# A change to a kernel

A Trainium2 kernel in raw Bass. Each change is traced through the code before it is run; then its result is given, and at the end why.

## The inputs

From the reference program:

~~~python
kernel_name = 'mk_seq_preln_d1_jaxref_r4_8b9ab8'
~~~

The reference program's inputs, by name, type and shape:

~~~text
L0_attn_x: float32 [2, 1024, 512]
L0_attn_Wq: float32 [512, 64]
L0_attn_Wk: float32 [512, 64]
L0_attn_Wv: float32 [512, 128]
L0_attn_Wo: float32 [128, 512]
L0_attn_Wb: float32 [512, 64]
L0_attn_bb: float32 [64]
L0_attn_Wd: float32 [512, 64]
L0_attn_bd: float32 [64]
L0_ffn_w1: float32 [1408, 512]
L0_ffn_w2: float32 [1408, 512]
L0_ffn_w3: float32 [512, 1408]
~~~

## The kernel

This version passes the check below. Parts that the changes do not touch are left out, as marked.

~~~python
import concourse.bass as bass
from concourse import mybir
from contextlib import ExitStack
class Steps:
    def __init__(self):
        self.n = 0
    def next(self):
        self.n += 1
        return self.n
def build_gated_delta_ternary_ffn(nc, x, Wq, Wk, Wv, Wo, Wb, bb, Wd, bd, w1, w2, w3, out):
    f32, f16, u32 = mybir.dt.float32, mybir.dt.float16, mybir.dt.uint32
    ALU, ACT, AX = mybir.AluOpType, mybir.ActivationFunctionType, mybir.AxisListType
    B, T, D = x.shape
    K, V, H = Wq.shape[1], Wv.shape[1], w1.shape[0]
    P = 128
# ... lines 16 to 18 left out
    NL = 7
# ... lines 20 to 35 left out
    assert B == 2 and 2 * K == P and V == P and DT == 4 and XS * D ** 0.5 < 65504 and XS_FAST * (8 * D) ** 0.5 < 65504 and HS * D < 65504 and 4 * HS_LAST * D < 65504
# ... lines 37 to 41 left out
    with ctx:
# ... lines 43 to 46 left out
        def sem(name):
            return ctx.enter_context(nc.semaphore(name))
# ... lines 49 to 58 left out
        X = sb("X", [P, NL, 2 * P])
# ... lines 60 to 77 left out
        mask = sb("mask", [P, NL, P // 2])
        sc = sb("sc", [P, B, P])
# ... lines 80 to 89 left out
        S = sb("S", [P, V])
# ... lines 91 to 111 left out
                  xn[:, 0, :, :].rearrange("p b d -> p (b d)").bitcast(f16)]
        split_N = [f.rearrange("p (n s d) -> p n s d", n=3, s=2) for f in flat_N]
        split_S = [f.rearrange("p (n s d) -> p n s d", n=4, s=2) for f in flat_S]
        T2, T3, T4 = (nat[1][:, n * H:(n + 1) * H].bitcast(f16).rearrange("p (t h) -> p t h", t=2) for n in range(3))
        T1 = w12T[:, DT:DT + 2, :]
        gate_w = [w12T[:, 2 * n:2 * n + 2, :] for n in range(2)]
        up_w = [w12T[:, DT + 2 * n:DT + 2 * n + 2, :] for n in range(2)]
        u2_kept = nat[1][:, 3 * H:3 * H + 2 * HP].rearrange("p (s n) -> p s n", s=2)
        u3_kept = nat[1][:, 3 * H + 2 * HP:3 * H + 3 * HP]
        scratch_front = [Scratch(w3T_flat[:, 8 * P * n:8 * P * (n + 1)]) for n in range(2)]
        scratch_late = [Scratch(w_nat[:, WN + at:WN + at + 8 * P]) for at in (XS_AT[2][1], T_END)]
        bank = [pb(f"ffn{n}") for n in range(3)]
        lev, oc, pd = pb("lev", n=1024), pb("oc", n=1024), pb("pd")
        pab = [lev[:, b * 512:(b + 1) * 512] for b in range(B)]
        pco = [oc[:, b * 512:(b + 1) * 512] for b in range(B)]
        own_at = oc[:, :].rearrange("p (b n) -> p b n", b=B)[:, :, 2 * P:2 * P + 1]
        gt_at = oc[:, :].rearrange("p (b n) -> p b n", b=B)[:, :, P:P + K]
        upd_at = lev[:, 0:P]
        xb_in = [[sem(f"x_in{c}_{b}") for b in range(B)] for c in range(C)]
        guess2_ready = sem("guess2_ready")
        var_ready, guess_ready = sem("var_ready"), sem("guess_ready")
        w_in = [[sem(f"w{n + 1}_load{h}") for h in range(2)] for n in range(3)]
        weights_in, wv_in, wo_in = sem("weights_in"), sem("wv_in"), sem("wo_in")
        bias_in = sem("bias_in")
        consts, filled, masks_made = sem("consts"), sem("filled"), sem("masks_made")
        resid_ready = sem("resid_ready")
        pool_steps, dve_steps, act_steps = sem("pool_steps"), sem("dve_steps"), sem("act_steps")
        stats_ready, rstd_ready = sem("stats_ready"), sem("rstd_ready")
        xn0_ready, xn1_ready = sem("xn0_ready"), sem("xn1_ready")
        steps_done = sem("steps_done")
        tile_T = sem("tile_T")
        xnT0_ready, xnT1_ready = sem("xnT0_ready"), sem("xnT1_ready")
        proj_done, v_done, v_stored = sem("proj_done"), sem("v_done"), sem("v_stored")
        z_copied, z_ready, beta_ready, u_ready = (sem("z_copied"), sem("z_ready"), sem("beta_ready"),
                                                  sem("u_ready"))
        stored = sem("stored")
        abs_done, abs_summed, sums_spread = sem("abs_done"), sem("abs_summed"), sem("sums_spread")
        ABS = (slice(0, 2), slice(2, 3))
        ABS_ACT, ABS_ACT_DONE = (3, 4, 2, 5, 6, 7, 8, 9), (6, 8)
        rounded12 = sem("rounded12")
        pool_rounded12, pool_rounded3 = sem("pool_rounded12"), sem("pool_rounded3")
        quantised12, quantised3 = sem("quantised12"), sem("quantised3")
        w12_in = [sem(f"w12_in{n}") for n in range(QS)]
        w3_in = [sem(f"w3_in{n}") for n in range(QS)]
        own_ready = sem("own_ready")
        factors_ready, chain_ready, levels_done = sem("factors_ready"), sem("chain_ready"), sem("levels_done")
        scores_ready, gt_ready, o_done = sem("scores_ready"), sem("gt_ready"), sem("o_done")
        state_ready, oT_ready, attn_done = sem("state_ready"), sem("oT_ready"), sem("attn_done")
        stats2_ready, rstd2_ready, xn2_ready = sem("stats2_ready"), sem("rstd2_ready"), sem("xn2_ready")
        xhi_ready, xlo0_ready, xlo1_ready = sem("xhi_ready"), sem("xlo0_ready"), sem("xlo1_ready")
        xT_in, xS_in = sem("xT_in"), sem("xS_in")
        gate_done, up_done = sem("gate_done"), sem("up_done")
        sig_ready, hid_ready, hi_ready, lo_ready = (sem("sig_ready"), sem("hid_ready"), sem("hi_ready"),
                                                    sem("lo_ready"))
        sums_ready, T_ready = sem("sums_ready"), sem("T_ready")
        m1_done, m2_done, m3_done, m4_done, m5_done, m6_done, m7_done = (sem(f"m{n}_done") for n in range(1, 8))
        seeded, u2_ready, u3_ready = sem("seeded"), sem("u2_ready"), sem("u3_ready")
        sig_a_ready, sig_b_ready, up_a_ready, up_b_ready = (sem("sig_a_ready"), sem("sig_b_ready"),
                                                            sem("up_a_ready"), sem("up_b_ready"))
        pool_hid = sem("pool_hid")
        d3_ready, d24_ready, dT_ready = sem("d3_ready"), sem("d24_ready"), sem("dT_ready")
        dhi_ready, dlo_ready = sem("dhi_ready"), sem("dlo_ready")
        dx_done, dy_done, dv_done, dz_done = sem("dx_done"), sem("dy_done"), sem("dv_done"), sem("dz_done")
        x_read, z_read = sem("x_read"), sem("z_read")
        down_done, y_ready, y_stored = sem("down_done"), sem("y_ready"), sem("y_stored")
        def steady(c):
            return c - len([q for q in QUICK if q < c])
        def kept(c, a, b):
            return store[:, c, a * P:b * P]
        def FG(c, l):
            if l == 0:
                return kept(c, 1, 3)
            return X_odd[:, l - 1, :] if c == 1 else X[:, l - 1, :]
        def F(c, l):
            return FG(c, l)[:, 0:P]
        def Gk(c, l):
            return FG(c, l)[:, P:2 * P]
        def halves(c):
            return xs_odd if c % 2 else xs
        def query_beta(c):
            return store[:, c, :].rearrange("p (a n) -> p a n", n=P)[:, 0:4:3, :]
        def key_decay(c):
            return kept(c, 1, 3).rearrange("p (a n) -> p a n", a=2)
        def half(b):
            return slice(b * K, (b + 1) * K)
        def second(ap, l):
            return ap.rearrange("p (n two h) -> p n two h", two=2, h=2 ** l)[:, :, 1, :]
        def level(ap, l):
            return ap.rearrange("p (n h) -> p n h", h=2 ** l)
        off = [0]
        for l in range(NL):
            off.append(off[-1] + P // 2 ** (l + 1))
        def tot_of(c, l):
            return tot[:, c % 2, off[l - 1]:off[l]]
# ... lines 206 to 219 left out
        def sums_at(which):
            return (lev, pd)[which][:, ABS[which]]
        UNITS = HT + DT
        PE_AFTER = {"levels": (2, 7), "o": (4, 9), "wo": (5, 10)}
        DVE_AFTER = {"chain0": (0, 5), "chain1": (0, 5), "masks": (2, 7), "state": (4, 9),
                     "resid": (5, 11), "norm2": (5, 11), "apply": (6, 12), "xlo": (7, 12)}
        ACT_AFTER = {"gt": (2, 7), "oT": (4, 9), "xhi": (7, 12)}
        POOL_AFTER = {"fetch": (0, 3), "norm2": (6, 11), "xlo": (7, 12)}
        SP_AFTER = {"turn": (7, 12)}
        DOWN = 2 * HT
        DVE_NEXT_FAST = {"chain0": (0, 5), "chain1": (0, 5), "masks": (2, 7), "state": (4, 8.5), "resid": (5, 11),
                         "norm2": (6, 11), "apply": (8, 12), "sums": (None, 12), "xlo": (9, 12), "xloS": (None, 12)}
        ACT_NEXT_FAST = {"gt": (2, 7), "oT": (4, 9), "xhiN": (8, 12), "xhiS": (9, 12)}
        POOL_NEXT_FAST = {"fetch": (0, 3), "norm2": (6, 11), "sums0": (7, None), "sums1": (7, None), "xlo": (7, None)}
        SP_NEXT_FAST = {"turn": (10, 12)}
        PE_FAST = {"levels": (0, 5), "o": (2, 8), "wo": (3, 9)}
        DVE_FAST = {"chain0": (-2, None), "chain1": (-2, None),
                    "chainA": (None, 2.5), "chainB": (None, 3), "chainC": (None, 3.5), "chainD": (None, 4),
                    "chainE": (None, 4.5), "masks0": (1.5, 6.5), "masks1": (1.5, 7), "masks2": (2, 7.5),
                    "masks3": (2.5, 8), "state": (3, 9), "resid0": (5, 10.5), "resid1": (5.5, 11),
                    "xlo": (DOWN, DOWN + 1), "xloS": (DOWN, DOWN + 1), "norm2a": (8.5, 11.5), "norm2b": (9, HT + 1),
                    "apply": (10, DOWN), "sums": (None, DOWN)}
        ACT_FAST = {"gt": (0, 6), "oT": (3, 9), "xhiN": (HT, HT + 2), "xhiS": (HT + 1, HT + 2)}
        POOL_FAST = {"fetch": (-1, 0), "sums0": (10, None), "sums1": (11, None), "norm2": (9, HT + 1)}
        SP_FAST = {"turn": (HT, HT + 1)}
        def placed(plain, next_fast, fast):
            at = {}
            for g in range(G - 1):
                for s, units in (fast if g in FAST else next_fast if g + 1 in FAST else plain).items():
                    for k, u in enumerate(units):
                        if u is not None:
                            key = (g, u) if u >= 0 else (g - 1, UNITS + u)
                            at.setdefault(key, []).append((s, 2 * g + 2 + k))
            return at
        PE_AT = placed(PE_AFTER, PE_AFTER, PE_FAST)
        DVE_AT = placed(DVE_AFTER, DVE_NEXT_FAST, DVE_FAST)
        ACT_AT = placed(ACT_AFTER, ACT_NEXT_FAST, ACT_FAST)
        POOL_AT = placed(POOL_AFTER, POOL_NEXT_FAST, POOL_FAST)
        SP_AT = placed(SP_AFTER, SP_NEXT_FAST, SP_FAST)
        W12_FRONT = 3
        W12_AT = {0: (3, 4), 1: (5, 6), 2: (7, 8), 3: (9, 10)}
        W3_AT = {4: (0, 1), 5: (2, 3), 6: (4, 5, 6), 7: (7, 8), 8: (9, 10)}
        R12_AT = {0: (7,), 1: (8,)}
        R12_POOL, R3_POOL = (9, 10), range(2 * DT)
        EXPS_AT = {11: (4,), 12: (5,), 13: (6,)}
        T_AT = {5: (3,), 6: (2,), 8: (4,), HT + 2: (1,)}
        GATES_AT = {12: (5,)}
        LATE_GATES = (1, 6)
        EARLY_POS = (4, 5)
        R3_CUT = (0, 5 * P, H)
        def tile(c, b):
            return x_sb[:, b, c, :]
        def xT(g):
            at = WN + g * XT
            return w_nat[:, at:at + XT].bitcast(f16).rearrange("p (s t n) -> p s t n", s=2, t=DT)
        def xT_tile(c, b):
            at = 2 * (c % 2) + b
            return xT(c // 2)[:, :, :, at * P:(at + 1) * P].rearrange("p s t n -> p (s t) n")
        def xn2(b):
            return xn2_flat[:, (1 - b) * D:(2 - b) * D]
        def xT_S(g):
            at = WN + XS_AT[g][0]
            return w_nat[:, at:at + 4 * 2 * HP].bitcast(f16).rearrange("p (n s t m) -> p n s t m", n=4, s=2, t=2)
        def xT_N(g):
            at = WN + XS_AT[g][1]
            return w_nat[:, at:at + 3 * 2 * HP].bitcast(f16).rearrange("p (n s t m) -> p n s t m", n=3, s=2, t=2)
        def A11(b):
            return xn2(b)[:, 0:HP]
        def A12(b):
            return xn2(b)[:, HP:D]
        def is_fast(c):
            return c // 2 in FAST
        def tokens_in(c):
            return 16 * sum(1 if is_fast(k) else B for k in range(c + 1))
        def sums_in(c):
            return 16 * len([k for k in range(c + 1) if is_fast(k)])
        def scale_of(c):
            return XS_FAST if is_fast(c) else XS
        def fast_n(g, u):
            return FAST.index(g) * HT + u
        def bank_a(u):
            return (bank[2], pd)[u % 2]
        def bank_c(u):
            return bank[u % 2]
        def hs(g):
            return HS_LAST if g == G - 1 else HS
        keep_at = ([xs[:, b, :, :].rearrange("p s d -> p (s d)").bitcast(f32) for b in range(B)]
                   + [w_nat[:, WN + at:WN + at + 512] for at in (XS_AT[2][1] + 640, XS_AT[2][1] + 640 + 512, T_END)])
        dsum = [f[:, 0:JD * HP].rearrange("p (j n) -> p j n", j=JD)
                for f in (x_all[:, :, :, :].rearrange("p a b d -> p (a b d)"),
                          x_all[:, :, :, :].rearrange("p a b d -> p (a b d)")[:, JD * HP:2 * JD * HP],
                          X[:, :, :].rearrange("p l n -> p (l n)"),
                          w_proj[:, :, :, :].rearrange("p a t n -> p (a t n)"))]
        dsplit = store[:, :, :].rearrange("p c n -> p (c n)").bitcast(f16)[:, 0:8 * JD * HP].rearrange(
            "p (n s j m) -> p n s j m", n=4, s=2, j=JD)
        DT1, DT2, DT3, DT4 = (w_nat[:, WN + at:WN + at + JD * P].bitcast(f16).rearrange("p (j n) -> p j n", j=JD)
# ... lines 316 to 340 left out
        def _(sp_):
# ... lines 342 to 355 left out
            for dst, w in ((wqk[:, :, 0:K], Wq), (wqk[:, :, K:2 * K], Wk), (wbd[:, :, 0:K], Wb),
                           (wbd[:, :, K:2 * K], Wd)):
# ... lines 358 to 434 left out
        def _(pool):
# ... lines 436 to 445 left out
            def make_masks(levels):
                pool.wait_ge(filled, 1)
# ... lines 448 to 470 left out
            def decay_logit(c):
                pool.wait_ge(z_copied, c + 1)
                pool.wait_ge(bias_in, 64)
                nc.gpsimd.tensor_scalar(scratch(c).z_pos, kept(c, 2, 3), bias[:, 1:2], 0.0, ALU.add, ALU.max)
            def gates(c):
                s = scratch(c)
                if c not in EARLY_POS:
                    decay_logit(c)
# ... lines 479 to 487 left out
            def fetch(c):
# ... lines 489 to 491 left out
                for l in range(NL):
# ... lines 493 to 495 left out
                    if l < NL - 1:
# ... lines 497 to 499 left out
                    if l < NL - 1:
# ... lines 501 to 527 left out
                if c > 1:
                    pool.wait_ge(xT_in, tokens_in(c - 2))
                if is_fast(c):
                    if is_fast(c - 2):
                        pool.wait_ge(xS_in, sums_in(c - 2))
                    pool.wait_ge(xhi_ready, B * c + 2)
                    for n in range(4):
                        done = nc.gpsimd.tensor_tensor(split_S[c % 2][:, n, 1, :], xsum[:, n, :],
                                                       split_S[c % 2][:, n, 0, :], ALU.subtract)
                    done.then_inc(xlo0_ready, 1)
                    return
                b = POOL_LO[c]
                pool.wait_ge(xhi_ready, B * c + b + 1)
                nc.gpsimd.tensor_tensor(halves(c)[:, b, 1, :], xn2(b), halves(c)[:, b, 0, :],
                                        ALU.subtract).then_inc((xlo0_ready, xlo1_ready)[b], 1)
            def sums0(c):
                pool.wait_ge(xn2_ready, B * c + 2)
                pool.wait_ge(xhi_ready, B * c)
                pool.wait_ge(xlo0_ready, c)
                pool.wait_ge(tile_T, 2 * C)
                nc.gpsimd.tensor_tensor(xsum[:, 2, :], A11(0), A11(1), ALU.subtract)
                link(nc.gpsimd.tensor_tensor(xsum[:, 0, :], A11(1), A12(1), ALU.add))
            def sums1(c):
                link(nc.gpsimd.tensor_tensor(xsum[:, 1, :], xsum[:, 0, :], A11(0), ALU.subtract))
                nc.gpsimd.tensor_tensor(xsum[:, 3, :], A12(0), xsum[:, 1, :], ALU.subtract).then_inc(sums_ready, 1)
            def hidden_b(g, u):
                n = fast_n(g, u)
                pool.wait_ge(hi_ready, g * HT + u - 1)
                pool.wait_ge(lo_ready, g * HT + u - 1)
                pool.wait_ge(sig_b_ready, n + 1)
                pool.wait_ge(up_b_ready, n + 1)
                if g == G - 1 and u > JD + 1:
                    pool.wait_ge(d24_ready, u - JD - 1)
                nc.gpsimd.tensor_tensor(hid_f32(g, u)[:, HP:2 * HP], sig[:, u % 2, HP:2 * HP], up[:, u % 2, HP:2 * HP],
                                        ALU.mult).then_inc(pool_hid, 1)
            def hidden_a(g, u):
                n = fast_n(g, u)
                pool.wait_ge(sig_a_ready, n + 1)
                pool.wait_ge(up_a_ready, n + 1)
                nc.gpsimd.tensor_tensor(hid_f32(g, u)[:, 0:HP], sig[:, u % 2, 0:HP], up[:, u % 2, 0:HP],
                                        ALU.mult).then_inc(pool_hid, 1)
                if g == G - 1 and u < JD:
                    pool.wait_ge(pool_hid, 2 * n + 2)
                    nc.gpsimd.tensor_tensor(dsum[2][:, u, :], hid_f32(g, u)[:, 0:HP], hid_f32(g, u)[:, HP:2 * HP],
                                            ALU.subtract).then_inc(d3_ready, 1)
            make_masks(range(3, NL))
            make_masks(range(0, 3))
            norm(2)
            gates(0)
            fetch(0)
            norm(4)
            gates(1)
            fetch(1)
            norm(5)
            norm(6)
            norm2(0)
            norm(7)
            xlo(0)
            xlo(1)
            gates(2)
            fetch(2)
            gates(3)
            for u in range(UNITS):
                if u == HT:
                    pool.wait_ge(quantised3, HT)
                    pool.wait_ge(quantised12, HT)
                    for c in EARLY_POS:
                        decay_logit(c)
                for s, c in POOL_AT.get((0, u), ()):
                    if s != "fetch" or c == 3:
                        attn(s, c)
                if u == 3:
                    pool.wait_ge(steps_done, 2)
                    for j in R12_POOL:
                        round12(j)
                    for k in R3_POOL:
                        round3(k)
            gates(4)
            fetch(4)
            gates(5)
            fetch(5)
            for g in FAST:
                for k in range(HT + 2):
                    if k > 1:
                        hidden_a(g, k - 2)
                    for s, c in POOL_AT.get((g, k), ()):
                        if (s, c) != ("fetch", 5):
                            attn(s, c)
                    if (g, k) == LATE_GATES:
                        gates(6)
                    if 1 <= k <= HT:
                        hidden_b(g, k - 1)
                for s, c in POOL_AT.get((g, UNITS - 1), ()):
                    attn(s, c)
                if g == 1:
                    gates(7)
        @block.scalar
        def _(act):
            st = Steps()
            def link(ins):
                ins.then_inc(act_steps, 1)
                act.wait_ge(act_steps, st.next())
            for b in range(B):
                nc.scalar.dma_start(bias[half(b), 0:1], bb.rearrange("(k o) -> k o", o=1)).then_inc(bias_in, 16)
                nc.scalar.dma_start(bias[half(b), 1:2], bd.rearrange("(k o) -> k o", o=1)).then_inc(bias_in, 16)
            nc.scalar.preload_act_table_set("natural_log_exp_and_others")
            def evacuate_T(c):
                act.wait_ge(tile_T, 2 * c + 1)
                if c > 1:
                    act.wait_ge(v_done, c - 1)
                nc.scalar.activation(turned(c)[:, :, 0, :], tiles(t_bank(c, 0)[:, :]), ACT.Copy
                                     ).then_inc(xnT0_ready, 1)
                if c in SPLIT_T:
                    return
                act.wait_ge(tile_T, 2 * c + 2)
                nc.scalar.activation(turned(c)[:, :, 1, :], tiles(t_bank(c, 1)[:, :]), ACT.Copy
# ... lines 644 to 655 left out
            def vcopy(c):
                act.wait_ge(v_done, c + 1)
                nc.scalar.activation(kept(c, 4, 6), pd[:, 0:B * V], ACT.Copy).then_inc(v_stored, 1)
# ... lines 659 to 664 left out
            def zcopy(c):
                act.wait_ge(proj_done, c + 1)
                z = z_bank(c)[:, :].rearrange("p (a b n) -> p a b n", a=2, b=B)
                for b in range(B):
                    nc.scalar.activation(query_beta(c)[half(b), :, :], z[0:K, :, b, :], ACT.Copy)
                    copied = nc.scalar.activation(key_decay(c)[half(b), :, :], z[K:2 * K, :, b, :], ACT.Copy)
                copied.then_inc(z_copied, 1)
            def exps(c):
                s = scratch(c)
                act.wait_ge(z_copied, c + 1)
                if c > 1:
                    act.wait_ge(stored, c - 1)
                nc.scalar.activation(s.z_abs, kept(c, 2, 3), ACT.Abs, bias=bias[:, 1:2])
                link(nc.scalar.activation(s.e_b, kept(c, 3, 4), ACT.Exp, scale=-1.0, bias=bias[:, 0:1]))
                link(nc.scalar.activation(s.e_d, s.z_abs, ACT.Exp, scale=-1.0))
                nc.scalar.activation(s.z_ln, s.e_d, ACT.Ln, bias=ones[:, 0:1]).then_inc(z_ready, 1)
            def absum(i):
                n, q = i // QU, i % QU
                act.wait_ge(w_in[n][q // 2], 16)
                k = ABS_ACT.index(i)
                if k > 1:
                    act.wait_ge(abs_done, k - 1)
                nc.scalar.activation((abs_out, abs_out3)[n // 2][k % 2], tiles(nat[n][:, q * SL:(q + 1) * SL]), ACT.Abs,
                                     accum_out=abs_part[:, n, q:q + 1]).then_inc(abs_done, 1)
            def sign12(j):
                if j in R12_POOL:
                    act.wait_ge(pool_rounded12, R12_POOL.index(j) + 1)
                else:
                    act.wait_ge(rounded12, j + 1)
                if j >= QS:
                    act.wait_ge(w12_in[j % QS], 16 * (j // QS))
                for n in range(2):
                    done = nc.scalar.activation(q12[:, j % QS, n, :], nat[n][:, j * D:(j + 1) * D], ACT.Sign,
                                                bias=unround[:, 0:1])
                done.then_inc(quantised12, 1)
            def sign3(j):
                act.wait_ge(pool_rounded3, DT if j < 5 else 2 * DT)
                if j == 0:
                    act.wait_ge(xT_in, 16 * B * 2)
                if j >= QS:
                    act.wait_ge(w3_in[j % QS], 16 * (j // QS))
                nc.scalar.activation(tiles(q3[:, j % QS, :]),
                                     nat[2].rearrange("p (t r) -> p t r", t=DT)[:, :, j * P:(j + 1) * P], ACT.Sign,
                                     bias=unround[:, 0:1]).then_inc(quantised3, 1)
            def attn(s, c):
                if s == "gt" and c < C - 1:
                    act.wait_ge(levels_done, c + 1)
                    nc.scalar.activation(GT[:, :].rearrange("p (b n) -> p b n", b=B), gt_at, ACT.Copy).then_inc(gt_ready, 1)
                if s == "oT":
                    act.wait_ge(o_done, c + 1)
                    if c > 0:
                        act.wait_ge(attn_done, c)
                    nc.scalar.activation(oT[:, :, :], oc[:, :].rearrange("p (b n) -> p b n", b=B)[:, :, 0:P],
                                         ACT.Copy).then_inc(oT_ready, 1)
                if s == "xhiN":
                    act.wait_ge(xT_in, tokens_in(c - 2))
                    act.wait_ge(xn2_ready, B * c + 2)
                    nc.scalar.activation(split_N[c % 2][:, :, 0, :],
                                         xn2_flat[:, HP:4 * HP].rearrange("p (n d) -> p n d", n=3), ACT.Copy
                                         ).then_inc(xhi_ready, 1)
                if s == "xhiS":
                    if c == 3:
                        for n in range(QS):
                            act.wait_ge(w3_in[n], 16 * len(range(n, HT, QS)))
                    act.wait_ge(xT_in, tokens_in(c - 2))
                    if is_fast(c - 2):
                        act.wait_ge(xS_in, sums_in(c - 2))
                    act.wait_ge(sums_ready, c - 2 * FAST[0] + 1)
                    nc.scalar.activation(split_S[c % 2][:, :, 0, :], xsum[:, :, :], ACT.Copy).then_inc(xhi_ready, 1)
                if s == "xhi":
                    if c > 1:
                        act.wait_ge(xT_in, tokens_in(c - 2))
                    if c == 1:
                        act.wait_ge(tile_T, 2 * 7)
                    if c == 3:
                        for n in range(QS):
                            act.wait_ge(w3_in[n], 16 * len(range(n, HT, QS)))
                    for b in range(B):
                        act.wait_ge(xn2_ready, B * c + b + 1)
                        nc.scalar.activation(halves(c)[:, b, 0, :], xn2(b), ACT.Copy).then_inc(xhi_ready, 1)
            act.wait_ge(filled, 1)
            act.wait_ge(consts, 1)
            guess(0)
            evacuate_T(0)
            guess(1)
            zcopy(0)
            evacuate_T(1)
            act.wait_ge(bias_in, 64)
            link(nc.scalar.activation(bias[:, 0:1], bias[:, 0:1], ACT.Copy, scale=-1.0))
            exps(0)
            apply(2)
            vcopy(0)
            guess(3)
            zcopy(1)
            evacuate_T(2)
# ... lines 760 to 766 left out
            attn("gt", 0)
# ... lines 768 to 774 left out
            attn("gt", 1)
# ... lines 776 to 801 left out
            def group(g):
                for u in range(UNITS):
# ... lines 804 to 809 left out
                    if 1 <= u <= HT:
# ... lines 811 to 813 left out
                        nc.scalar.activation(hid[:, 0, u - 1, :], hid32[:, (u - 1) % 2, :],
                                             ACT.Copy).then_inc(hi_ready, 1)
# ... lines 816 to 828 left out
            def seed(g, u):
# ... lines 830 to 835 left out
                nc.scalar.activation(bank_c(u)[:, 0:HP], bank_a(u)[:, 0:HP], ACT.Copy).then_inc(seeded, 1)
            def keep_u2(g, u):
# ... lines 838 to 841 left out
                nc.scalar.activation(u2_kept[:, u % 2, :], bank_a(u)[:, 0:HP], ACT.Copy, scale=hs(g) / XS_FAST
                                     ).then_inc(u2_ready, 1)
            def keep_u3(g, u):
# ... lines 845 to 848 left out
                nc.scalar.activation(u3_kept[:, :], bank_a(u)[:, 0:HP], ACT.Copy, scale=hs(g) / XS_FAST
# ... lines 850 to 864 left out
            def hidden_hi(g, u):
# ... lines 866 to 868 left out
                nc.scalar.activation(hid[:, 0, u, :], hid_f32(g, u), ACT.Copy).then_inc(hi_ready, 1)
            def down_hi_early():
                act.wait_ge(d24_ready, JD)
                nc.scalar.activation(dsplit[:, 1, 0, :, :], dsum[1], ACT.Copy).then_inc(dhi_ready, 1)
                nc.scalar.activation(dsplit[:, 0, 0, :, :], dsum[0], ACT.Copy).then_inc(dhi_ready, 1)
            def down_hi_late():
                act.wait_ge(d3_ready, JD)
                nc.scalar.activation(dsplit[:, 2, 0, :, :], dsum[2], ACT.Copy).then_inc(dhi_ready, 1)
                nc.scalar.activation(dsplit[:, 3, 0, :, :], dsum[3], ACT.Copy).then_inc(dhi_ready, 1)
# ... lines 878 to 915 left out
        def _(dve):
# ... lines 917 to 1006 left out
            def chain(c, levels):
                for l in levels:
# ... lines 1009 to 1013 left out
                    if l < NL - 1:
# ... lines 1015 to 1017 left out
            def attn(s, c):
                if s == "chain0":
                    dve.wait_ge(factors_ready, c + 1)
                    dve.wait_ge(stored, c + 1)
                    if c > 1:
                        dve.wait_ge(levels_done, c)
                    chain(c, range(0, 4))
                if s == "chain1":
                    chain(c, range(4, NL))
                if s == "chainA":
                    dve.wait_ge(factors_ready, c + 1)
                    dve.wait_ge(stored, c + 1)
                    dve.wait_ge(levels_done, c)
                    chain(c, (0,))
                if s == "chainB":
                    chain(c, (1, 2))
                if s == "chainC":
                    chain(c, (3,))
                if s == "chainD":
                    chain(c, (4, 5))
                if s == "chainE":
                    chain(c, (6,))
                if s == "norm2a":
                    dve.wait_ge(resid_ready, c + 1)
                    carry_wait()
                    nc.vector.bn_stats(stats2[:, c, 0, :], tile(c, 0))
                if s == "norm2b":
                    link(nc.vector.bn_stats(stats2[:, c, 1, :], tile(c, 1)))
                    carry_wait()
                    for b in range(B):
                        done = nc.vector.bn_aggr(mv2[:, c, b, :], stats2[:, c, b, :])
                    done.then_inc(stats2_ready, 1)
                if s == "sums":
                    dve.wait_ge(xn2_ready, B * c + 2)
                    dve.wait_ge(xhi_ready, B * c)
                    dve.wait_ge(xlo0_ready, c)
                    nc.vector.tensor_tensor(xsum[:, 2, :], A11(0), A11(1), ALU.subtract)
                    link(nc.vector.tensor_tensor(xsum[:, 0, :], A11(1), A12(1), ALU.add))
                    link(nc.vector.tensor_tensor(xsum[:, 1, :], xsum[:, 0, :], A11(0), ALU.subtract))
                    nc.vector.tensor_tensor(xsum[:, 3, :], A12(0), xsum[:, 1, :], ALU.subtract).then_inc(sums_ready, 1)
                if s == "xloS":
                    dve.wait_ge(xhi_ready, B * c + 2)
                    nc.vector.tensor_tensor(split_S[c % 2][:, :, 1, :], xsum[:, :, :], split_S[c % 2][:, :, 0, :],
                                            ALU.subtract).then_inc(xlo0_ready, 1)
                if s in ("masks", "masks0", "masks1", "masks2", "masks3"):
                    dve.wait_ge(levels_done, c + 1)
                    if c == 0:
                        dve.wait_ge(masks_made, 2)
                    else:
                        dve.wait_ge(o_done, c)
                    scores = lev[:, :].rearrange("p (b n) -> p b n", b=B)
                    for l in {"masks": range(NL), "masks0": (0, 1), "masks1": (2, 3), "masks2": (4, 5), "masks3": (6,)}[s]:
                        n, h = P // 2 ** (l + 1), 2 ** l
                        link(nc.vector.copy_predicated(
                            sc[:, :, :].rearrange("p b (n two h) -> p b n two h", two=2, h=h)[:, :, :, 1, :],
                            level(mask[:, l, :], l).unsqueeze(1).broadcast_to([P, B, n, h]).bitcast(u32),
                            scores[:, :, l * K:(l + 1) * K].rearrange("p b (n h) -> p b n h", h=h)))
                    if s in ("masks0", "masks1", "masks2"):
                        return
                    if c < C - 1:
                        dve.wait_ge(gt_ready, c + 1)
                    nc.vector.copy_predicated(
                        sc[:, :, :], ident[:, :].unsqueeze(1).broadcast_to([P, B, P]).bitcast(u32),
                        own_at.broadcast_to([P, B, P])).then_inc(scores_ready, 1)
                if s == "state" and c < C - 1:
                    dve.wait_ge(o_done, c + 1)
                    for b in range(B):
                        if c == 0:
                            done = nc.vector.tensor_copy(S[half(b), :], upd_at[half(b), :])
                        else:
                            done = nc.vector.scalar_tensor_tensor(
                                S[half(b), :], S[half(b), :], tot_of(c, NL)[half(b), :], upd_at[half(b), :],
                                ALU.mult, ALU.add)
                    done.then_inc(state_ready, 1)
                if s in ("resid", "resid0", "resid1"):
                    dve.wait_ge(attn_done, c + 1)
                    for b in {"resid": (0, 1), "resid0": (0,), "resid1": (1,)}[s]:
                        done = nc.vector.tensor_tensor(tile(c, b), tile(c, b), wo_bank(c, b)[:, :], ALU.add)
                    if s != "resid0":
                        done.then_inc(resid_ready, 1)
                if s == "norm2":
                    dve.wait_ge(resid_ready, c + 1)
                    statistics(c, stats2, mv2, stats2_ready)
                if s == "apply":
                    dve.wait_ge(rstd2_ready, c + 1)
                    if c > 0:
                        dve.wait_ge(xhi_ready, B * c)
                        if not is_fast(c):
                            dve.wait_ge(xlo0_ready, c)
                        dve.wait_ge(xlo1_ready, c)
                    for b in range(B):
                        nc.vector.tensor_scalar(xn2(b), tile(c, b), mv2[:, c, b, 0:1], rs2[:, c, b:b + 1],
                                                ALU.subtract, ALU.mult).then_inc(xn2_ready, 1)
                if s == "xlo" and is_fast(c):
                    dve.wait_ge(xT_in, tokens_in(c - 2))
                    dve.wait_ge(xhi_ready, B * c + 1)
                    nc.vector.tensor_tensor(split_N[c % 2][:, :, 1, :],
                                            xn2_flat[:, HP:4 * HP].rearrange("p (n d) -> p n d", n=3),
                                            split_N[c % 2][:, :, 0, :], ALU.subtract).then_inc(xlo1_ready, 1)
# ... lines 1117 to 1124 left out
            nc.vector.memset(sc[:, :, :], 0.0)
            nc.vector.memset(tmk[:, :, :], 1.0)
            nc.vector.memset(ones[:, :], 1.0).then_inc(filled, 1)
# ... lines 1128 to 1145 left out
            attn("masks", 0)
# ... lines 1147 to 1152 left out
            attn("masks", 1)
# ... lines 1154 to 1366 left out
        def _(pe):
# ... lines 1368 to 1376 left out
            def project_z(c):
                pe.wait_ge(xnT0_ready, c + 1)
                pe.wait_ge(xnT1_ready, c + 1)
                if c > 0:
                    pe.wait_ge(z_copied, c)
                for a, w in enumerate((wqk, wbd)):
                    for t in range(DT):
                        done = nc.tensor.matmul(z_bank(c)[:, a * 256:(a + 1) * 256], w[:, t, :],
                                                turned(c)[:, t, :, :], start=t == 0, stop=t == DT - 1)
                done.then_inc(proj_done, 1)
            def project_z_of(c, b):
                pe.wait_ge((xnT0_ready, xnT1_ready)[b], c + 1)
                if c > 0:
                    pe.wait_ge(z_copied, c)
                for a, w in enumerate((wqk, wbd)):
                    at = a * 256 + b * P
                    if c == 0 and b == 0:
                        pe.wait_ge(weights_in, 16 * 4)
                    for t in range(DT):
                        done = nc.tensor.matmul(z_bank(c)[:, at:at + P], w[:, t, :], turned(c)[:, t, b, :],
                                                start=t == 0, stop=t == DT - 1)
                if b == B - 1:
                    done.then_inc(proj_done, 1)
            def project_v(c, batches=range(B)):
                if c > 0:
                    pe.wait_ge(v_stored, c)
                for b in batches:
                    for t in range(DT):
                        done = nc.tensor.matmul(pd[:, b * V:(b + 1) * V], turned(c)[:, t, b, :], wv[:, t, :],
                                                start=t == 0, stop=t == DT - 1)
                if b == B - 1:
                    done.then_inc(v_done, 1)
            def spread(which):
                pe.wait_ge(abs_summed, which + 1)
                pe.wait_ge((resid_ready, v_stored)[which], (2, FRONT)[which])
                nc.tensor.matmul(sums_at(which), ones[:, :], abs_sum[:, ABS[which]], start=True, stop=True
                                 ).then_inc(sums_spread, 1)
            def attn(s, c):
                if s == "levels":
                    pe.wait_ge(chain_ready, c + 1)
                    if c > 0:
                        pe.wait_ge(state_ready, c)
                        pe.wait_ge(oT_ready, c)
                        if c > 1:
                            pe.wait_ge(resid_ready, c)
                    for l in range(NL - 1):
                        for a in range(2):
                            for b in range(B):
                                nc.tensor.matmul(pab[b][half(a), l * K + a * K // 2:l * K + (a + 1) * K // 2],
                                                 Gk(c, l)[half(b), half(a)],
                                                 second(F(c, l)[half(b), half(a)], l), start=True, stop=True)
                    for b in range(B):
                        nc.tensor.matmul(pab[b][half(0), (NL - 1) * K:NL * K], Gk(c, NL - 1)[half(b), half(0)],
                                         second(F(c, NL - 1)[half(b), :], NL - 1), start=True, stop=True)
                    pe.wait_ge(own_ready, c + 1)
                    for a in range(2):
                        for b in range(B):
                            done = nc.tensor.matmul(pco[b][half(a), 2 * P:2 * P + 1], own[half(b), c % 2, half(a)],
                                                    ones[half(b), 0:1], start=True, stop=True)
                    if c < C - 1:
                        for a in range(2):
                            for b in range(B):
                                done = nc.tensor.matmul(gt_at[half(a), b, :], Gk(c, NL)[half(b), half(a)],
                                                        ident[half(b), half(b)], start=True, stop=True)
                    if c > 0:
                        for a in range(2):
                            for b in range(B):
                                done = nc.tensor.matmul(pco[b][half(a), 0:P], S[half(b), half(a)], F(c, NL)[half(b), :],
                                                        start=True, stop=False)
                    done.then_inc(levels_done, 1)
                if s == "o":
                    pe.wait_ge(scores_ready, c + 1)
                    for b in range(B):
                        for a in range(2):
                            done = nc.tensor.matmul(pco[b][half(a), 0:P], kept(c, 4 + b, 5 + b)[:, half(a)],
                                                    sc[:, b, :], start=c == 0, stop=True)
                    if c < C - 1:
                        pe.wait_ge(gt_ready, c + 1)
                        for b in range(B):
                            done = nc.tensor.matmul(upd_at[half(b), :], GT[:, half(b)], kept(c, 4 + b, 5 + b),
                                                    start=True, stop=True)
                    done.then_inc(o_done, 1)
                if s == "wo":
                    pe.wait_ge(oT_ready, c + 1)
                    if c > 0:
                        pe.wait_ge(state_ready, min(c + 1, C - 1))
                    else:
                        pe.wait_ge(xnT0_ready, 5)
                        pe.wait_ge(xnT1_ready, 5)
                    for b in range(B):
                        done = nc.tensor.matmul(wo_bank(c, b)[:, :], oT[:, b, :], wo[:, :], start=True, stop=True)
                    done.then_inc(attn_done, 1)
            def turn(c):
                for b in range(B):
                    transposes(c, b)
            def keep_warm(count):
                for n in range(count):
                    at = n % 4 * 2 * P
                    nc.tensor.matmul(lev[:, at:at + 2 * P], ident16[:, 0:P], ident16[:, 0:2 * P], start=True, stop=True)
            keep_warm(24)
            transposes(0, 0)
            keep_warm(4)
            transposes(0, 1)
            project_z_of(0, 0)
            project_z_of(0, 1)
            pe.wait_ge(wv_in, 16)
            project_v(0, (0,))
            turn(1)
            project_v(0, (1,))
            project_z(1)
            turn(2)
            project_v(1)
            project_z(2)
            turn(3)
            project_v(2)
            attn("levels", 0)
            project_z(3)
            attn("o", 0)
            turn(4)
            project_v(3)
            pe.wait_ge(wo_in, 16)
            attn("wo", 0)
            attn("levels", 1)
            project_z(4)
            attn("o", 1)
            pe.wait_ge(resid_ready, 1)
            turn(5)
            project_v(4)
            attn("wo", 1)
            project_z(5)
            turn(6)
            spread(0)
            project_v(5)
            project_z(6)
            turn(7)
            project_v(6)
            project_z(7)
            project_v(7)
            def bank_free(g, n):
                m = n - 3
                if m < 0:
                    if n < 2 and g > 0:
                        pe.wait_ge(y_ready, g * DT - 1 + n)
                    return
                if m < 2 * HT:
                    pe.wait_ge(hid_ready if m % 2 else sig_ready, g * HT + m // 2 + 1)
                else:
                    pe.wait_ge(y_ready, g * DT + m - 2 * HT + 1)
            def group(g):
                pe.wait_ge(xT_in, tokens_in(2 * g + 1))
                for u in range(UNITS):
                    if u < HT:
                        if g == 0:
                            pe.wait_ge(w12_in[u % QS], 16 * (u // QS + 1))
                        for a in range(2):
                            n = 2 * u + a
                            bank_free(g, n)
# ... lines 1534 to 1750 left out
~~~

## The check

Each version is built for the chip and then run in the instruction-level simulator with its race detector on. The run must end, and the outputs must be finite and agree with the reference within bounds. A version can fail by a data race, a semaphore race, a deadlock, NaN or inf, wrong values, a read of memory that it has not written, or a refusal by the build. The simulator fills memory that was never written with NaN and refuses most reads of bytes that still belong to an earlier tile.

## Change 1, to the kernel above

~~~diff
--- before.py
+++ after.py
@@ -156,6 +156,7 @@
         own_ready = sem("own_ready")
         factors_ready, chain_ready, levels_done = sem("factors_ready"), sem("chain_ready"), sem("levels_done")
         scores_ready, gt_ready, o_done = sem("scores_ready"), sem("gt_ready"), sem("o_done")
+        square_ready = sem("square_ready")
         state_ready, oT_ready, attn_done = sem("state_ready"), sem("oT_ready"), sem("attn_done")
         stats2_ready, rstd2_ready, xn2_ready = sem("stats2_ready"), sem("rstd2_ready"), sem("xn2_ready")
         xhi_ready, xlo0_ready, xlo1_ready = sem("xhi_ready"), sem("xlo0_ready"), sem("xlo1_ready")
@@ -710,6 +711,14 @@
                 if s == "gt" and c < C - 1:
                     act.wait_ge(levels_done, c + 1)
                     nc.scalar.activation(GT[:, :].rearrange("p (b n) -> p b n", b=B), gt_at, ACT.Copy).then_inc(gt_ready, 1)
+                if s == "gt":
+                    act.wait_ge(levels_done, c + 1)
+                    if c == 0:
+                        act.wait_ge(filled, 1)
+                    else:
+                        act.wait_ge(o_done, c)
+                    nc.scalar.activation(sc[half(0), :, K:P], lev[:, :].rearrange("p (b n) -> p b n", b=B)[half(0), :, (NL - 1) * K:NL * K],
+                                         ACT.Copy).then_inc(square_ready, 1)
                 if s == "oT":
                     act.wait_ge(o_done, c + 1)
                     if c > 0:
@@ -1066,7 +1075,7 @@
                     else:
                         dve.wait_ge(o_done, c)
                     scores = lev[:, :].rearrange("p (b n) -> p b n", b=B)
-                    for l in {"masks": range(NL), "masks0": (0, 1), "masks1": (2, 3), "masks2": (4, 5), "masks3": (6,)}[s]:
+                    for l in {"masks": range(NL - 1), "masks0": (0, 1), "masks1": (2, 3), "masks2": (4,), "masks3": (5,)}[s]:
                         n, h = P // 2 ** (l + 1), 2 ** l
                         link(nc.vector.copy_predicated(
                             sc[:, :, :].rearrange("p b (n two h) -> p b n two h", two=2, h=h)[:, :, :, 1, :],
@@ -1446,6 +1455,7 @@
                     done.then_inc(levels_done, 1)
                 if s == "o":
                     pe.wait_ge(scores_ready, c + 1)
+                    pe.wait_ge(square_ready, c + 1)
                     for b in range(B):
                         for a in range(2):
                             done = nc.tensor.matmul(pco[b][half(a), 0:P], kept(c, 4 + b, 5 + b)[:, half(a)],
~~~

### Trace

1. Hunks in order.
   - Hunk 1 adds the semaphore `square_ready`.
   - Hunk 2 adds, under `if s == "gt"` on ScalarE, a wait on `levels_done`, a wait on `filled` or `o_done`, and a copy from `lev` (PSUM, partitions 0–63, columns 384–447 of each 512-column half) into `sc[0:64, :, 64:128]` (SBUF).
   - Hunk 3 drops level 6 from `"masks"` on VectorE and regroups the split steps: `masks2` is (4,), `masks3` is (5,).
   - Hunk 4 adds `pe.wait_ge(square_ready, c + 1)` before the "o" matmuls.

2. Shapes. K = 64, P = 128, NL = 7. The source is `lev` viewed as [128, 2, 512], sliced to [64, 2, 64]. The destination is [64, 2, 64]. ScalarE may read PSUM and write SBUF, so the operands are legal. The bytes are those PE writes in `pab[b][half(0), (NL - 1) * K:NL * K]`, the only level 6 product, and only on partitions 0–63. The read is of written PSUM.

3. Does an unmasked copy carry the same values as the level 6 merge? At l = 6, n = 1 and h = 64, so the removed merge targeted columns 64–127. Key rows 0–63 against query columns 64–127 are all in the level 6 block. The code that makes `mask` is left out, but the PE writes only `half(0)` for this level, which fits a mask of ones there and zeros below. Rows 64–127 are still handled by levels 0–5 and the diagonal. The values look right.

4. Do the regrouped levels cover everything? (0,1), (2,3), (4,), (5,) give 0 to 5, and `range(NL - 1)` gives the same. `masks0`, `masks1`, `masks2` return early, and `masks3` does the diagonal merge. Coverage is complete together with the new copy.

5. Counting `square_ready`. Each `attn("gt", c)` adds 1, c = 7 included because the second `if` has no `c < C - 1`. The "gt" tables place chunks 2 to 7, and the printed calls cover 0 and 1. PE waits for c + 1. ScalarE is the only incrementer and works in order of c, so a wait is met only by its own increment.

6. Can the new waits deadlock? ScalarE in "gt" for c waits `o_done >= c`, which is PE's "o" of chunk c - 1. That needs `scores_ready` c and `square_ready` c, both from the previous chunk. For c = 0 it is `filled`. For c = 1, PE issues "o" 0 before "levels" 1. No cycle appears in the printed lines.

7. Is the write into `sc` ordered with VectorE's writes into `sc`? VectorE in "masks" waits `levels_done >= c + 1` and `masks_made` or `o_done >= c`. ScalarE waits the same `levels_done` and `filled` or `o_done`. For c = 0, level 0 of VectorE writes columns 1, 3, ..., 127 of both batches on all 128 partitions. ScalarE writes columns 64–127 on partitions 0–63. Columns 65, 67, ..., 127 on partitions 0–63 are in both access patterns. Level 5 (h = 32) covers columns 96–127 as well.

8. Is any edge hidden between the two? The only handoff from ScalarE to VectorE in this step is `dve.wait_ge(gt_ready, c + 1)`. That increment is attached to the `GT` copy, which is issued before the new copy, so it does not cover it. It also comes after the level merges. No printed VectorE line in "masks" waits on `square_ready`, and ScalarE waits on nothing VectorE does in this chunk's merges. The final merge writes all of `sc[:, :, :]` under the `ident` predicate, so it overlaps the ScalarE copy too. Its predicate is zero in the off-diagonal square, as level masks should be, so values might survive, but the destination patterns still overlap without order.

9. PSUM. `lev` spans two banks, columns 0–511 for b = 0 and 512–1023 for b = 1. VectorE reads `scores[:, :, l * K:(l + 1) * K]` from both banks, partitions 0–127. ScalarE now reads both banks on partitions 0–63. The Trainium skill's PSUM page says that two engines on one bank and one 32-partition quadrant at the same time collide, reads against reads included, even at disjoint columns. Both engines are released by the same `levels_done` value. For c = 0 to 6 ScalarE first does the short `GT` copy while VectorE runs six linked merges; for c = 7 it starts directly. Nothing keeps them apart. The old code had ScalarE in `oc` while VectorE read `lev`, and `gt_ready` guarded the `own_at` read of `oc`.

10. The PE side. "o" waits both semaphores, so its `sc` read is ordered after both writers. The next "levels" write to `lev` follows PE's own wait on `square_ready`, so the new read is finished by then. Those accesses close.

11. Weighing. Values, counts and progress hold. The unordered pair is ScalarE's new copy against VectorE's level and diagonal merges, in `sc` and in both `lev` banks, already at chunk 0. The lack of an edge holds on every schedule, so the race detector is expected to report it first.

Verdict before the run: it fails with a data race (chance of passing: 5 in 100).

### Result

The version failed with a data race.

~~~text
PsumBankConflict: PSUM bank conflict (core 0): DVE READ(lev) and the earlier Activation READ(lev) both use PSUM bank 3, partitions 0-31, and nothing orders them: the earlier instruction is Activation instruction #54 and engine DVE is only synchronized with Activation instructions through #40.
Prior Instruction I-1171 : ACT Activation wait:S[filled]>=1 out=[dt.float32@sc_set+64:[[256, 64], [128, 2], [1, 64]]] in=[dt.float32@lev_set+384:[[1024, 64], [512, 2], [1, 64]], 0, 1, 0] func=ActivationFunctionType.Copy  update:S[square_ready]++1
Current Instruction I-2243 : DVE CopyPredicated wait:S[masks_made]>=2 out=[dt.float32@sc_set+1:[[256, 128], [2, 128]]] in=[dt.uint32@mask_set:[[448, 128], [0, 2], [1, 64]], dt.float32@lev_set:[[1024, 128], [512, 2], [1, 64]]]  update:S[dve_steps]++1
~~~

## Trying a fix

Step 9 found this fault: Activation I-1171, the `square_ready` copy, and DVE I-2243, the level 0 merge, both read `lev` in bank 3, partitions 0-31, and DVE is synchronized only through #40, before #54. VectorE must wait for `square_ready` before its merges, which also orders `sc`.

~~~diff
--- before.py
+++ after.py
@@ -1075,4 +1075,5 @@
                     else:
                         dve.wait_ge(o_done, c)
+                    dve.wait_ge(square_ready, c + 1)
                     scores = lev[:, :].rearrange("p (b n) -> p b n", b=B)
                     for l in {"masks": range(NL - 1), "masks0": (0, 1), "masks1": (2, 3), "masks2": (4,), "masks3": (5,)}[s]:
~~~

The wait puts every read of `lev` and write of `sc` by VectorE's merges for a chunk after the ScalarE copy, and `o_done` orders the next copy after them. Counts match, one per chunk. Two risks remain: `masks0` now needs `gt` earlier, at 6.5 against 6, among left-out group waits; and level masks in left-out lines must be zero in the square, since the merges now follow. Both are likely fine. Chance of passing: 77 in 100.

The patched version passed the check.

The run confirms that the wait removes the conflict, ends without deadlock, and gives values within bounds with the merges after the copy; the patched version was not run on a chip. The patch cures the fault and keeps the whole change. It gives up the overlap of VectorE's merges with the copy and, for chunks 0 to 6, with the earlier `GT` copy from `oc`. The forecast guessed at the masks and group waits in left-out lines.

## Why change 1 failed

The deciding rule is the bank and quadrant rule, stated by the message and by the Trainium skill's PSUM page, which counts reads against reads at disjoint columns. Before the change VectorE alone read the scores in `lev` during the merges: the ScalarE copy in "gt" reads `oc`, and `gt_ready` precedes VectorE's `own_at` read.

A chip would be harmed when the reads overlap: the page reports an error status and mostly wrong data for colliding readers. Both are released by the same `levels_done`, so overlap is likely; not run.

The trace in hindsight. The forecast of the trace was right. Steps 8 and 9 decided it, and both hold. The result confirms the PSUM conflict at the chunk 0 pair. It does not report the overlap in `sc` from steps 7 and 8, but the wait in the patched version orders those writes as well. Step 3, on the mask of level 6, and the predicate remark in step 8 rest on the left-out code that fills `mask` and `ident`. The patched version keeps the unmasked copy, lets the merges follow it and passes, so both are borne out within the bounds of the check.

To carry over. When part of a PSUM evacuation moves to another engine, check for an edge between the two readers per bank and 32-partition quadrant, even if both only read disjoint columns. A semaphore that only the later consumer awaits does not order them.
